# A change to a kernel

A Trainium2 kernel in raw Bass. Each change is traced through the code before it is run; then its result is given, and at the end why.

## The inputs

From the reference program:

~~~python
kernel_name = 'mk_gnn_resnorm_d2_gnn_r32_9d88b7'
~~~

The reference program's inputs, by name, type and shape:

~~~text
x: float32 [3125, 256]
src: int32 [50000]
dst: int32 [50000]
edge_type_8: int32 [50000]
L0_gnn_W1l: float32 [256, 256]
L0_gnn_b1l: float32 [256]
L0_gnn_W1r: float32 [256, 256]
L0_gnn_W2l: float32 [256, 256]
L0_gnn_b2l: float32 [256]
L0_gnn_W2r: float32 [256, 256]
L0_gnn_W3l: float32 [256, 256]
L0_gnn_b3l: float32 [256]
L0_gnn_W3r: float32 [256, 256]
L1_gnn_W0: float32 [8, 256, 256]
L1_gnn_b0: float32 [256]
L1_gnn_W1: float32 [8, 256, 256]
L1_gnn_b1: float32 [256]
~~~

## The kernel

This version passes the check below. Parts that the changes do not touch are left out, as marked.

~~~python
from contextlib import ExitStack
import concourse.bass as bass
from concourse import mybir
P = 128
G = 7
LEAD = 3
COUNTS = (2, 4, G, G)
ALL, END = "all", "end"
SLOTS = 4
EPS = 1e-5
def build(nc, x, src, dst, edge_type, sage_w, sage_b, rel_w, rel_b, out, n_edges, n_rel):
    fp32, i32, u32 = mybir.dt.float32, mybir.dt.int32, mybir.dt.uint32
    ALU, ACT, AX = mybir.AluOpType, mybir.ActivationFunctionType, mybir.AxisListType
    n_pad, D = x.shape
    TILES = n_pad // P
    CHUNKS = src.shape[0] // P
    GROUPS = CHUNKS // G
    ROUNDS = GROUPS // SLOTS
    assert CHUNKS == ROUNDS * SLOTS * G and GROUPS <= P and CHUNKS <= 512
    DK = D // P
    CB = -(-CHUNKS // P)
    LAST = CHUNKS - (CB - 1) * P
    SAGE = len(sage_w)
    LAYERS = SAGE + len(rel_w)
    QR = 2
    QN = n_rel // QR
    RH = n_rel // 2
    DW = D + 1
    TB, KB, NB = 5, 2, 3
    assert TILES < 1 << TB and (GROUPS * (TILES - 1) << 2 * TB + NB) < 1 << 24
    ROW = GROUPS + 40
    EXTRA = 2
    X_BANK, TAIL_BANK = 3, 4
    ctx = ExitStack()
    with ctx:
        def sb(name, shape, dt):
            return ctx.enter_context(nc.sbuf_tensor(name, shape, dt))
        def sem(name):
            return ctx.enter_context(nc.semaphore(name))
        h_dram = [nc.dram_tensor(f"h{n}_rows", (n_pad, D), fp32).ap() for n in range(SAGE - 1)]
        x1_dram = nc.dram_tensor("x1_rows", (n_pad, D), fp32).ap()
        rel_dram = [nc.dram_tensor(f"rel{n}_rows", (n_rel, n_pad, D), fp32).ap() for n in range(LAYERS - SAGE)]
        sources = [x, *h_dram] + [r.rearrange("r n d -> (r n) d") for r in rel_dram]
        acc = sb("acc", [P, TILES, DW], fp32)
        right = sb("right", [P, TILES, D], fp32)
# ... lines 46 to 62 left out
        rdeg = sb("rdeg", [P, TILES], fp32)
# ... lines 64 to 71 left out
        plan_i = sb("plan_i", [1, 3, GROUPS], i32)
        words = sb("words", [1, 2, GROUPS], i32)
        counts = sb("counts", [1, 1], i32)
        stats = sb("stats", [P, 6], fp32)
        mv = sb("mv", [P, 2], fp32)
        std = sb("std", [P, 2], fp32)
        x_tile = sb("x_tile", [P, D], fp32)
        xT = sb("xT", [P, D], fp32)
        entry = sb("entry", [P, D], fp32)
        sumsT = sb("sumsT", [P, D], fp32)
        h_new = sb("h_new", [P, D], fp32)
        x_res = sb("x_res", [P, D], fp32)
        turned = sb("turned", [P, D], fp32)
        rel_out = sb("rel_out", [P, 2, RH, D], fp32)
        ps = ctx.enter_context(nc.psum_tensor("ps", [P, 8, 512], fp32))
        ps_x = ps[:, X_BANK, 0:D]
        ps_tail = ps[:, TAIL_BANK, 0:D]
        rel_bank = [(*range(TAIL_BANK + 1, 8), X_BANK)[q % (8 - TAIL_BANK)] for q in range(QN)]
        ps_ends = ps[0:1, X_BANK, 0:3 * GROUPS].rearrange("p (e g) -> p e g", e=3)
        raw_loaded = [sem(f"raw_loaded{k}") for k in range(3)]
        ends_loaded = sem("ends_loaded")
        sage_w_loaded, bias_loaded = sem("sage_w_loaded"), sem("bias_loaded")
        rel_w_loaded = [sem(f"rel_w_loaded{n}") for n in range(LAYERS - SAGE)]
        identity_ready, constants = sem("identity_ready"), sem("constants")
        raw_floated, cols_turned = sem("raw_floated"), sem("cols_turned")
# ... lines 97 to 101 left out
        landed = [[sem(f"landed{s}_{j}") for j in range(G)] for s in range(SLOTS)]
        first_marked, first_summed = sem("first_marked"), sem("first_summed")
        group_over = sem("group_over")
        cleared = sem("cleared")
        extra_marked = [sem(f"extra_marked{n}") for n in range(LAYERS)]
        extra_summed = [sem(f"extra_summed{n}") for n in range(LAYERS)]
        added = [sem(f"added{n}") for n in range(LAYERS)]
        waited = sem("waited")
        x_loaded, x_turned, x_kept = sem("x_loaded"), sem("x_turned"), sem("x_kept")
        deg_clamped, deg_ready = sem("deg_clamped"), sem("deg_ready")
        sums_turned, sums_kept, x_right_ready = sem("sums_turned"), sem("sums_kept"), sem("x_right_ready")
        y_ready, biased, h_ready = sem("y_ready"), sem("biased"), sem("h_ready")
        h_stored = sem("h_stored")
        tile_turned, tile_kept = sem("tile_turned"), sem("tile_kept")
        right_ready, right_kept = sem("right_ready"), sem("right_kept")
        copied = sem("copied")
        rel_ready = sem("rel_ready")
        rel_biased, rel_relu = sem("rel_biased"), sem("rel_relu")
# ... lines 120 to 124 left out
        block = ctx.enter_context(nc.Block())
        def node_rows(dram, t):
            return dram[bass.ds(t * P, P), :]
        def tile_of(buffer, t, width):
            return buffer[:, bass.ds(t, 1), 0:width].rearrange("p a d -> p (a d)")
        def group_cols(cols, g):
            return cols[:, bass.ds(g * -G + (GROUPS - 1) * G, G)]
        def tile_number(k):
            return nc.s_assert_within(k, 0, TILES - 1,
                                      skip_runtime_bounds_check_because="the words hold numbers of tiles only")
        def wait_apart(eng):
            eng.sem_inc(waited, 1)
        def load_word(eng, n, g, bits):
            return eng.snap(eng.value_load(words[0:1, n, bass.ds(g, 1)], min_val=0, max_val=(1 << bits) - 1))
        def bits_of(word, low, width):
            return (word >> low) & ((1 << width) - 1)
        def layer_groups(eng, group, loads_unit, has_second):
            def whole_round(i):
                for s in range(SLOTS):
                    g = SLOTS * i + s
                    if isinstance(g, int) and g < 2:
                        group(g, s, i, 0, None, load_word(eng, 1, g, KB + 2 * TB + 1) if loads_unit else None)
                        continue
                    word = load_word(eng, 1, g, KB + 2 * TB + 1)
                    kind, k = bits_of(word, 0, KB), tile_number(bits_of(word, KB, TB))
                    with eng.If(kind == 1):
                        group(g, s, i, 1, k, word)
                    if has_second:
                        with eng.If(kind == 2):
                            group(g, s, i, 2, k, word)
                        with eng.If(kind == 0):
                            group(g, s, i, 0, None, word)
                    else:
                        with eng.If(kind != 1):
                            group(g, s, i, 0, None, word)
            whole_round(0)
            with eng.Fori(1, ROUNDS - 1) as i:
                whole_round(i)
            whole_round(ROUNDS - 1)
        def units_left(eng, taken, unit_of, has_second):
            with eng.Fori(taken, 2 * TILES) as unit:
                with eng.If((unit & 1) == 0):
                    unit_of(1, tile_number(unit >> 1))
                if has_second:
                    with eng.If((unit & 1) == 1):
                        unit_of(2, tile_number(unit >> 1))
        @block.sync
        def _(sp):
# ... lines 173 to 188 left out
            def load_rel_w(n):
                for k in range(DK):
                    sp.dma_start(w_rel[:, k, :, :],
                                 rel_w[n][:, k * P:(k + 1) * P, :].rearrange("r p o -> p r o")
                                 ).then_inc(rel_w_loaded[n], 16)
            load_rel_w(0)
            def store_h(dram, n, k, t):
                sp.wait_ge(h_ready, n * TILES + k + 1)
                sp.dma_start(node_rows(dram, t), h_new[:, :]).then_inc(
                    out_stored if dram is out else h_stored, 16)
            def store_rels(n, k, t):
                for h in range(2):
                    sp.wait_ge(rel_relu, (n * TILES + k) * 2 + h + 1)
                    sp.dma_start(rel_dram[n][RH * h:RH * (h + 1), bass.ds(t * P, P), :]
                                 .rearrange("r p d -> p r d"), rel_out[:, h, :, :]).then_inc(rel_stored[h], 16)
            sp.dma_start(x_tile[:, :], node_rows(x, TILES - 1)).then_inc(x_loaded, 16)
            with sp.Fori(0, TILES - 1) as k:
                t = sp.snap(k * -1 + (TILES - 1))
                sp.wait_ge(x_turned, k + 1)
                sp.dma_start(x_tile[:, :], node_rows(x, t - 1)).then_inc(x_loaded, 16)
                store_h(h_dram[0], 0, k, t)
            store_h(h_dram[0], 0, TILES - 1, 0)
            for n in range(1, SAGE - 2):
                with sp.Fori(0, TILES) as k:
                    store_h(h_dram[n], n, k, sp.snap(k * -1 + (TILES - 1)))
            n = SAGE - 2
            sp.dma_start(x_res[:, :], node_rows(x, TILES - 1)).then_inc(res_loaded, 16)
            with sp.Fori(0, TILES - 1) as k:
                t = sp.snap(k * -1 + (TILES - 1))
                store_h(h_dram[n], n, k, t)
                sp.wait_ge(res_used, k + 1)
                sp.dma_start(x_res[:, :], node_rows(x, t - 1)).then_inc(res_loaded, 16)
            store_h(h_dram[n], n, TILES - 1, 0)
            n = SAGE - 1
            with sp.Fori(0, TILES) as k:
                t = sp.snap(k * -1 + (TILES - 1))
                store_h(x1_dram, n, k, t)
                store_rels(0, k, t)
            sp.wait_ge(rel_ready, QN * TILES)
            load_rel_w(1)
            with sp.Fori(0, TILES) as k:
                store_rels(1, k, sp.snap(k * -1 + (TILES - 1)))
            sp.wait_ge(h_stored, 16 * (SAGE * TILES + 1))
            sp.wait_ge(res_used, TILES)
            sp.dma_start(x_res[:, :], node_rows(x1_dram, TILES - 1)).then_inc(res_loaded, 16)
            with sp.Fori(0, TILES - 1) as k:
                t = sp.snap(k * -1 + (TILES - 1))
                sp.wait_ge(res_used, TILES + k + 1)
                sp.dma_start(x_res[:, :], node_rows(x1_dram, t - 1)).then_inc(res_loaded, 16)
                store_h(out, SAGE, k, t)
            store_h(out, SAGE, TILES - 1, 0)
# ... lines 240 to 243 left out
        def _(pool):
# ... lines 245 to 259 left out
            for n in range(LAYERS):
                if 0 < n < SAGE:
                    pool.wait_ge(h_stored, 16 * (n * TILES + 1))
                elif n >= SAGE:
                    for h in range(2):
                        pool.wait_ge(rel_stored[h], 16 * ((n - SAGE + 1) * TILES + 1))
                with pool.Fori(0, ROUNDS) as i:
                    for s in range(SLOTS):
                        pool.wait_ge(idx_ready, n * GROUPS + SLOTS * i + s + 1)
                        wait_apart(pool)
                        for j in range(G):
                            pool.indirect_dma_start(
                                out=ring[:, s, j, 0:D], out_offset=None, in_=sources[n],
                                in_offset=bass.IndirectOffsetOnAxis(ap=idx[:, s, j:j + 1], axis=0),
                            ).then_inc(landed[s][j], 16)
        @block.scalar
        def _(act):
            def indices(n, g, s):
                cols = src_cols if n < SAGE else rel_cols
                act.activation(idx[:, s, :], group_cols(cols, g), ACT.Copy).then_inc(idx_ready, 1)
            def keep_turned(n, k):
                act.wait_ge(tile_turned, n * TILES + k + 1)
                if 0 < n < SAGE - 1 or n == SAGE - 1:
                    act.wait_ge(right_ready, min(n, SAGE - 1) * TILES if n == SAGE - 1 else n * TILES + k)
                act.activation(turned[:, :], ps_tail, ACT.Copy).then_inc(tile_kept, 1)
            def clear_tile(t):
                act.activation(tile_of(acc, t, DW), zeros[:, :], ACT.Copy).then_inc(cleared, 1)
            def tail(n, kind, k, over):
                t = None if k is None else k * -1 + (TILES - 1)
                if kind == 1 and n <= SAGE:
                    act.wait_ge(group_over, n * GROUPS + over)
                    act.activation(entry[:, :], tile_of(acc, t, D), ACT.Copy).then_inc(copied, 1)
                if kind == 1 and n == 0:
                    act.wait_ge(x_turned, k + 1)
                    act.activation(xT[:, :], ps_x, ACT.Copy).then_inc(x_kept, 1)
                if kind == 1 and n < SAGE:
                    act.wait_ge(sums_turned, n * TILES + k + 1)
                    act.activation(sumsT[:, :], ps_tail, ACT.Copy).then_inc(sums_kept, 1)
                    if n == 0:
                        act.wait_ge(deg_ready, k + 1)
                        wait_apart(act)
                    clear_tile(t)
                    if n < SAGE - 1:
                        act.wait_ge(biased, n * TILES + k + 1)
                        act.activation(h_new[:, :], h_new[:, :], ACT.Relu).then_inc(h_ready, 1)
                if kind == 1 and n in (SAGE - 1, LAYERS - 1):
                    act.wait_ge(aggregated, (n // SAGE) * TILES + k + 1)
                    act.activation(std[:, 0:1], mv[:, 1:2], ACT.Sqrt, bias=eps[:, :]).then_inc(std_ready, 1)
                if kind == 1 and n == SAGE - 1 or kind == 1 and n == SAGE or kind == 2 and n < SAGE - 1:
                    keep_turned(n, k)
                if kind == 1 and n == SAGE:
                    clear_tile(t)
            act.wait_ge(constants, 6)
            act.activation(first_root[:, :], eps[:, :], ACT.Sqrt)
            act.activation(acc[:, :, :], zeros[:, :].rearrange("p (a d) -> p a d", a=1).to_broadcast([P, TILES, DW]),
                           ACT.Copy).then_inc(cleared, 1)
            act.wait_ge(src_ready, 1)
            for n in range(LAYERS):
                if n > 0:
                    act.wait_ge(group_over, n * GROUPS)
                if n == SAGE:
                    act.wait_ge(rel_cols_ready, 1)
                for s in range(SLOTS):
                    indices(n, s, s)
                if n == 0:
                    act.wait_ge(words_ready, 1)
                def group(g, s, i, kind, k, word, n=n):
                    if not isinstance(g, int) or 1 <= g <= GROUPS - SLOTS:
                        act.wait_ge(group_over, n * GROUPS + g)
                        indices(n, g - 1 + SLOTS, (s - 1) % SLOTS)
                    tail(n, kind, k, g)
# ... lines 331 to 334 left out
        def _(pe):
            def turn(target, source):
                for d in range(DK):
                    last = pe.transpose(target[:, d * P:(d + 1) * P], source[:, d * P:(d + 1) * P], ident[:, :])
                return last
            def multiply(target, source, w, start=True, stop=True):
                for d in range(DK):
                    last = pe.matmul(target, source[:, d * P:(d + 1) * P], w[d],
                                     start=start and d == 0, stop=stop and d == DK - 1)
                return last
            def sage_weights(n, m):
                return [w_sage[:, n, m, d, :] for d in range(DK)]
            def rel_product(m, k, q):
                before = max(p for p in range(-QN, q) if rel_bank[p % QN] == rel_bank[q])
                pe.wait_ge(rel_biased, (m * TILES + k + 1) * QN + before + 1)
                multiply(ps[:, rel_bank[q], :], turned,
                         [w_rel[:, d, q * QR:(q + 1) * QR, :].rearrange("p r o -> p (r o)")
                          for d in range(DK)]).then_inc(rel_ready, 1)
            def turn_new(n, k):
                pe.wait_ge(h_ready, n * TILES + k + 1)
                turn(ps_tail, h_new).then_inc(tile_turned, 1)
            def tail(n, kind, k, j):
                if kind == 1 and n == 0:
                    if j == 0:
                        pe.wait_ge(x_loaded, 16 * (k + 1))
                        pe.wait_ge(right_kept, 2 * k + 1)
                        turn(ps_x, x_tile).then_inc(x_turned, 1)
                    if j == ALL:
                        pe.wait_ge(x_kept, k + 1)
                        multiply(ps_x, xT, sage_weights(0, 1)).then_inc(x_right_ready, 1)
                if kind == 1 and n < SAGE:
                    if j == 2:
                        pe.wait_ge(right_kept, 2 * k + 1 if n == 0 else TILES + n * TILES + (k if n < SAGE - 1 else 0) + 1)
                        pe.wait_ge(copied, n * TILES + k + 1)
                        turn(ps_tail, entry).then_inc(sums_turned, 1)
                    if j == END:
                        pe.wait_ge(sums_kept, n * TILES + k + 1)
                        multiply(ps_tail, sumsT, sage_weights(n, 0)).then_inc(y_ready, 1)
                if kind == 2 and n < SAGE - 1:
                    if j == 2:
                        turn_new(n, k)
                    if j == END:
                        pe.wait_ge(tile_kept, n * TILES + k + 1)
                        multiply(ps_tail, turned, sage_weights(n + 1, 1)).then_inc(right_ready, 1)
                if kind == 2 and n == SAGE - 1:
                    if j == ALL:
                        turn_new(n, k)
                    if j == END:
                        pe.wait_ge(tile_kept, n * TILES + k + 1)
                        for q in range(QN):
                            rel_product(0, k, q)
                if n == SAGE:
                    if kind == 1 and j == 2:
                        pe.wait_ge(copied, n * TILES + k + 1)
                        turn(ps_tail, entry).then_inc(tile_turned, 1)
                    if kind == 1 and j == END:
                        pe.wait_ge(tile_kept, n * TILES + k + 1)
                        rel_product(1, k, 0)
                        rel_product(1, k, 1)
                    if kind == 2 and j in (0, END):
                        rel_product(1, k, 3 if j == END else 2)
            pe.wait_ge(identity_ready, 1)
            for k in range(3):
                pe.wait_ge(raw_floated, k + 1)
                for b in range(CB):
                    n = LAST if b == CB - 1 else P
                    last = pe.transpose(ps[:, k, b * P:b * P + n], raw_f[0:n, k, b, :], ident[0:n, 0:n])
                last.then_inc(cols_turned, 1)
# ... lines 403 to 411 left out
            for n in range(LAYERS):
                if n in (SAGE - 1, SAGE):
                    pe.wait_ge(rel_w_loaded[n - SAGE + 1], 16 * DK)
                if n == 0:
                    pe.wait_ge(sage_w_loaded, 16 * 2 * SAGE)
                def group(g, s, i, kind, k, word, n=n):
                    h = s % 2
                    span_word = load_word(pe, 0, g, 24)
                    before, extra = span_word >> (2 * TB + NB), bits_of(span_word, NB, TB)
                    needed = bits_of(span_word, 0, NB)
                    pe.wait_ge(first_marked, n * GROUPS + g + 1)
                    if n > 0 or not isinstance(g, int) or g >= 2:
                        pe.wait_ge(group_over, n * GROUPS + g - 1)
                    def product(j, start=False, stop=False):
                        pe.wait_ge(landed[s][j], 16 * (n * ROUNDS + i + 1))
                        return pe.matmul(ps[:, h, 0:DW], onehot[:, h, j, :], ring[:, s, j, :],
                                         start=start, stop=stop)
                    for j in range(LEAD, G - 1):
                        product(j, start=j == LEAD)
                        tail(n, kind, k, j - LEAD)
                    with pe.If(needed > 3):
                        product(G - 1)
                        for j in range(LEAD):
                            last = product(j, stop=j == LEAD - 1)
                        last.then_inc(first_summed, 1)
                    with pe.If(needed < 4):
                        for j in range(LEAD):
                            pe.wait_ge(landed[s][j], 16 * (n * ROUNDS + i + 1))
                        product(G - 1, stop=True).then_inc(first_summed, 1)
                    tail(n, kind, k, ALL)
                    with pe.If(extra > 0):
                        with pe.Fori(before + 1, before + extra + 1) as number:
                            pe.wait_ge(extra_marked[n], number)
                            def products(count):
                                for j in range(count):
                                    last = pe.matmul(ps[:, EXTRA, 0:DW], onehot[:, EXTRA, j, :], ring[:, s, j, :],
                                                     start=(j == 0), stop=(j == count - 1))
                                last.then_inc(extra_summed[n], 1)
                            for code, count in enumerate(COUNTS):
                                with pe.If((needed & 3) == code):
                                    products(count)
                    tail(n, kind, k, END)
# ... lines 454 to 456 left out
                    def unit(kind, k, n=n):
                        for j in (*range(G), ALL, END):
                            tail(n, kind, k, j)
                    units_left(pe, taken, unit, True)
        @block.vector
        def _(dve):
            linked = [0]
            def link(ins):
                linked[0] += 1
                ins.then_inc(dve_link, 1)
                dve.wait_ge(dve_link, linked[0])
# ... lines 468 to 498 left out
            dve.scalar_tensor_tensor(ends[:, 2:3], needs[:, 0:1], 2.0, needs[:, 2:3],
                                     op0=ALU.mult, op1=ALU.add).then_inc(ends_found, 1)
            (high, extra, through, before, word, avail, taken_by, change, shifted, other, unit_row, low, needed) = (
                plan[0:1, n, :] for n in range(13))
# ... lines 503 to 524 left out
            link(dve.tensor_scalar(avail[:, 2:GROUPS], rows[0][:, 2:GROUPS], -2.0, 2.0 * (TILES - 1),
                                   op0=ALU.mult, op1=ALU.add))
            link(dve.tensor_tensor_scan(taken_by[:, 1:GROUPS + 1], ones[0:1, 0:GROUPS], avail[:, 0:GROUPS], 0.0,
                                        op0=ALU.add, op1=ALU.min))
            link(dve.tensor_copy(counts[0:1, 0:1], taken_by[:, GROUPS:GROUPS + 1]))
            link(dve.tensor_tensor(change[:, 0:GROUPS], taken_by[:, 1:GROUPS + 1], taken_by[:, 0:GROUPS],
                                   op=ALU.subtract))
            unit_i, tile_i, second_i = (plan_i[0:1, n, :] for n in range(3))
            link(dve.tensor_copy(unit_i, taken_by[:, 0:GROUPS]))
            link(dve.tensor_scalar(tile_i, unit_i, 1, None, op0=ALU.arith_shift_right))
            link(dve.tensor_scalar(second_i, unit_i, 1, None, op0=ALU.bitwise_and))
            link(dve.scalar_tensor_tensor(unit_row[:, 0:GROUPS], tile_i, float(1 << KB), second_i,
                                          op0=ALU.mult, op1=ALU.add))
            link(dve.scalar_tensor_tensor(unit_row[:, 0:GROUPS], unit_row[:, 0:GROUPS], 1.0, change[:, 0:GROUPS],
                                          op0=ALU.add, op1=ALU.mult))
            link(dve.scalar_tensor_tensor(unit_row[:, 0:GROUPS], high[:, 1:GROUPS + 1], float(1 << KB + TB),
                                          unit_row[:, 0:GROUPS], op0=ALU.mult, op1=ALU.add))
            link(dve.tensor_scalar(extra[:, 0:GROUPS], extra[:, 0:GROUPS], 1.0, float(1 << KB + 2 * TB),
                                   op0=ALU.min, op1=ALU.mult))
            link(dve.tensor_tensor(words[0:1, 1, :], extra[:, 1:GROUPS + 1], unit_row[:, 0:GROUPS], op=ALU.add))
            dve.sem_inc(words_ready, 1)
            dve.wait_ge(cols_turned, 3)
            dve.scalar_tensor_tensor(rel_cols[:, :], ps[:, 2, 0:CHUNKS], float(n_pad), src_cols[:, :],
                                     op0=ALU.mult, op1=ALU.add).then_inc(rel_cols_ready, 1)
            dve.wait_ge(dst_masked, 1)
            dve.wait_ge(bias_loaded, 16 * LAYERS)
            def mark(buffer, g, t):
                return dve.tensor_tensor(
                    onehot[:, buffer, :, :],
                    node_row[:, bass.ds(t * P, P)].rearrange("p (a d) -> p a d", a=1).to_broadcast([P, G, P]),
                    group_cols(dst_cols, g).rearrange("p (g a) -> p g a", a=1).to_broadcast([P, G, P]),
                    op=ALU.is_equal)
            def mark_extra(n, g, t):
                mark(EXTRA, g, tile_number(t)).then_inc(extra_marked[n], 1)
            def add(n, bank, t):
                dve.tensor_tensor(tile_of(acc, t, DW), tile_of(acc, t, DW), ps[:, bank, 0:DW],
                                  op=ALU.add).then_inc(added[n], 1)
            def bias_rel_product(m, k, q):
                dve.wait_ge(rel_ready, (m * TILES + k) * QN + q + 1)
                if q % (QN // 2) == 0:
                    dve.wait_ge(rel_stored[2 * q // QN], 16 * (m * TILES + k + 1))
                part = rel_out[:, q * QR // RH, q * QR % RH:q * QR % RH + QR, :]
                dve.tensor_tensor(part, ps[:, rel_bank[q], :].rearrange("p (r d) -> p r d", r=QR),
                                  bias_rel[:, m:m + 1, :].to_broadcast([P, QR, D]),
                                  op=ALU.add).then_inc(rel_biased, 1)
                if q % (QN // 2) == QN // 2 - 1:
                    half = rel_out[:, 2 * q // QN, :, :]
                    dve.wait_ge(rel_biased, (m * TILES + k + 1) * QN + q + 1)
                    dve.tensor_scalar(half, half, 0.0, None, op0=ALU.max).then_inc(rel_relu, 1)
            def layer_norm(m, k, aside):
                done = m * TILES + k + 1
                dve.bn_stats(stats[:, :], h_new[:, :]).then_inc(stats_ready, 1)
                dve.wait_ge(stats_ready, done)
                wait_apart(dve)
                dve.bn_aggr(mv[:, :], stats[:, :]).then_inc(aggregated, 1)
                aside()
                dve.wait_ge(std_ready, done)
                dve.reciprocal(std[:, 1:2], std[:, 0:1]).then_inc(inverse_ready, 1)
                dve.wait_ge(inverse_ready, done)
                dve.tensor_scalar(h_new[:, :], h_new[:, :], mv[:, 0:1], std[:, 1:2],
                                  op0=ALU.subtract, op1=ALU.mult).then_inc(h_ready, 1)
            def tail(n, kind, k, over, aside=lambda: None):
                t = None if k is None else k * -1 + (TILES - 1)
                norm = kind == 1 and n in (SAGE - 1, LAYERS - 1)
                if not norm:
                    aside()
                if kind == 1 and n == 0:
                    factor = rdeg[:, bass.ds(t, 1)]
                    dve.wait_ge(group_over, over)
                    dve.tensor_scalar(factor, acc[:, bass.ds(t, 1), D:DW].rearrange("p a d -> p (a d)"), 1.0, None,
                                      op0=ALU.max).then_inc(deg_clamped, 1)
                    dve.wait_ge(deg_clamped, k + 1)
                    wait_apart(dve)
                    dve.reciprocal(factor, factor).then_inc(deg_ready, 1)
                    dve.wait_ge(x_right_ready, k + 1)
                    dve.tensor_tensor(tile_of(right, t, D), ps_x, bias_sage[:, 0, :],
                                      op=ALU.add).then_inc(right_kept, 1)
                if kind == 1 and n < SAGE:
                    dve.wait_ge(h_stored, 16 * (n * TILES + k + 1))
                    if n == 0:
                        dve.wait_ge(deg_ready, k + 1)
                        dve.wait_ge(right_kept, 2 * k + 2)
                    dve.wait_ge(y_ready, n * TILES + k + 1)
                    dve.scalar_tensor_tensor(h_new[:, :], ps_tail, rdeg[:, bass.ds(t, 1)], tile_of(right, t, D),
                                             op0=ALU.mult, op1=ALU.add).then_inc(biased, 1)
                    if n == SAGE - 1:
                        dve.wait_ge(biased, n * TILES + k + 1)
                        wait_apart(dve)
                        layer_norm(0, k, aside)
                if kind == 2 and n < SAGE - 1:
                    if n == SAGE - 2:
                        dve.wait_ge(res_loaded, 16 * (k + 1))
                        dve.tensor_tensor(x_res[:, :], x_res[:, :], bias_sage[:, n + 1, :],
                                          op=ALU.add).then_inc(res_biased, 1)
                        dve.wait_ge(res_biased, k + 1)
                    dve.wait_ge(right_ready, n * TILES + k + 1)
                    kept = dve.tensor_tensor(tile_of(right, t, D), ps_tail,
                                             x_res[:, :] if n == SAGE - 2 else bias_sage[:, n + 1, :], op=ALU.add)
                    kept.then_inc(right_kept, 1)
                    if n == SAGE - 2:
                        dve.wait_ge(right_kept, TILES + n * TILES + k + 2)
                        dve.sem_inc(res_used, 1)
                if kind == 2 and n == SAGE - 1:
                    for q in range(QN):
                        bias_rel_product(0, k, q)
                if n == SAGE:
                    for q in ([], [0, 1], range(2, QN))[kind]:
                        bias_rel_product(1, k, q)
                if n == LAYERS - 1 and kind == 1:
                    dve.wait_ge(group_over, n * GROUPS + over)
                    dve.wait_ge(res_loaded, 16 * (TILES + k + 1))
                    dve.wait_ge(out_stored, 16 * (k + 1))
                    dve.tensor_tensor(h_new[:, :], tile_of(acc, t, D), x_res[:, :], op=ALU.add).then_inc(res_used, 1)
                    dve.wait_ge(res_used, TILES + k + 1)
                    wait_apart(dve)
                    layer_norm(1, k, aside)
            for n in range(LAYERS):
                span_word = load_word(dve, 0, 0, 24)
                high = bits_of(span_word, NB + TB, TB)
                mark(0, 0, tile_number(high)).then_inc(first_marked, 1)
                with dve.If(bits_of(span_word, NB, TB) > 0):
                    mark_extra(n, 0, high - 1)
                dve.wait_ge(cleared, n * TILES + 1)
                if n == LAYERS - 1:
                    dve.wait_ge(h_stored, 16 * (SAGE * TILES + 1))
                def group(g, s, i, kind, k, word, n=n):
                    h = s % 2
                    span_word = load_word(dve, 0, g, 24)
                    before, extra = span_word >> (2 * TB + NB), bits_of(span_word, NB, TB)
                    high = tile_number(bits_of(span_word, NB + TB, TB))
                    if not (isinstance(g, int) and g == GROUPS - 1):
                        mark(1 - h, g + 1, tile_number(bits_of(word, KB + TB, TB))).then_inc(first_marked, 1)
                    dve.wait_ge(first_summed, n * GROUPS + g + 1)
                    if not (isinstance(g, int) and g == 0):
                        dve.wait_ge(added[n], before + g)
                    add(n, h, high)
                    with dve.If(extra > 0):
                        dve.wait_ge(extra_summed[n], before + 1)
                        dve.wait_ge(added[n], before + g + 1)
                        add(n, EXTRA, tile_number(high - 1))
                        with dve.If(extra > 1):
                            with dve.Fori(before + 2, before + extra + 1) as number:
                                t = high + before - number
                                mark_extra(n, g, t)
                                dve.wait_ge(extra_summed[n], number)
                                dve.wait_ge(added[n], number + g)
                                add(n, EXTRA, tile_number(t))
                    dve.wait_ge(added[n], before + extra + g + 1)
                    dve.sem_inc(group_over, 1)
                    def aside():
                        if not (isinstance(g, int) and g == GROUPS - 1):
                            with dve.If((word >> (KB + 2 * TB)) > 0):
                                mark_extra(n, g + 1, bits_of(word, KB + TB, TB) - 1)
                    tail(n, kind, k, g, aside)
                layer_groups(dve, group, True, n < LAYERS - 1)
                taken = dve.value_load(counts[0:1, 0:1], min_val=0, max_val=2 * TILES - 2)
                def unit(kind, k, n=n):
                    tail(n, kind, k, GROUPS)
                units_left(dve, taken, unit, n < LAYERS - 1)
def kernel(**inputs):
    import numpy as np
# ... lines 686 to 701 left out
    t = {k: nc.dram_tensor(f"in_{k}", a.shape, mybir.dt.from_np(a.dtype), kind="ExternalInput").ap()
         for k, a in arrays.items()}
    out = nc.dram_tensor("out", arrays["x"].shape, mybir.dt.float32, kind="ExternalOutput").ap()
# ... lines 705 to 710 left out
~~~

## The check

Each version is built for the chip and then run in the instruction-level simulator with its race detector on. The run must end, and the outputs must be finite and agree with the reference within bounds. A version can fail by a data race, a semaphore race, a deadlock, NaN or inf, wrong values, a read of memory that it has not written, or a refusal by the build. The simulator fills memory that was never written with NaN and refuses most reads of bytes that still belong to an earlier tile.

## Change 1, to the kernel above

~~~diff
--- before.py
+++ after.py
@@ -80,6 +80,7 @@
         entry = sb("entry", [P, D], fp32)
         sumsT = sb("sumsT", [P, D], fp32)
         h_new = sb("h_new", [P, D], fp32)
+        z_new = sb("z_new", [P, D], fp32)
         x_res = sb("x_res", [P, D], fp32)
         turned = sb("turned", [P, D], fp32)
         rel_out = sb("rel_out", [P, 2, RH, D], fp32)
@@ -110,6 +111,7 @@
         x_loaded, x_turned, x_kept = sem("x_loaded"), sem("x_turned"), sem("x_kept")
         deg_clamped, deg_ready = sem("deg_clamped"), sem("deg_ready")
         sums_turned, sums_kept, x_right_ready = sem("sums_turned"), sem("sums_kept"), sem("x_right_ready")
+        z_ready, z_kept = sem("z_ready"), sem("z_kept")
         y_ready, biased, h_ready = sem("y_ready"), sem("biased"), sem("h_ready")
         h_stored = sem("h_stored")
         tile_turned, tile_kept = sem("tile_turned"), sem("tile_kept")
@@ -143,9 +145,9 @@
                 for s in range(SLOTS):
                     g = SLOTS * i + s
                     if isinstance(g, int) and g < 2:
-                        group(g, s, i, 0, None, load_word(eng, 1, g, KB + 2 * TB + 1) if loads_unit else None)
+                        group(g, s, i, 0, None, load_word(eng, 1, g, KB + 3 * TB + 1) if loads_unit else None)
                         continue
-                    word = load_word(eng, 1, g, KB + 2 * TB + 1)
+                    word = load_word(eng, 1, g, KB + 3 * TB + 1)
                     kind, k = bits_of(word, 0, KB), tile_number(bits_of(word, KB, TB))
                     with eng.If(kind == 1):
                         group(g, s, i, 1, k, word)
@@ -212,13 +214,16 @@
                 with sp.Fori(0, TILES) as k:
                     store_h(h_dram[n], n, k, sp.snap(k * -1 + (TILES - 1)))
             n = SAGE - 2
+            def store_z(k, t):
+                sp.wait_ge(z_kept, k + 1)
+                sp.dma_start(node_rows(h_dram[n], t), z_new[:, :]).then_inc(h_stored, 16)
             sp.dma_start(x_res[:, :], node_rows(x, TILES - 1)).then_inc(res_loaded, 16)
             with sp.Fori(0, TILES - 1) as k:
                 t = sp.snap(k * -1 + (TILES - 1))
-                store_h(h_dram[n], n, k, t)
+                store_z(k, t)
                 sp.wait_ge(res_used, k + 1)
                 sp.dma_start(x_res[:, :], node_rows(x, t - 1)).then_inc(res_loaded, 16)
-            store_h(h_dram[n], n, TILES - 1, 0)
+            store_z(TILES - 1, 0)
             n = SAGE - 1
             with sp.Fori(0, TILES) as k:
                 t = sp.snap(k * -1 + (TILES - 1))
@@ -286,27 +291,32 @@
                 act.activation(tile_of(acc, t, DW), zeros[:, :], ACT.Copy).then_inc(cleared, 1)
             def tail(n, kind, k, over):
                 t = None if k is None else k * -1 + (TILES - 1)
-                if kind == 1 and n <= SAGE:
+                if kind == 1 and n <= SAGE and n != SAGE - 1:
                     act.wait_ge(group_over, n * GROUPS + over)
                     act.activation(entry[:, :], tile_of(acc, t, D), ACT.Copy).then_inc(copied, 1)
                 if kind == 1 and n == 0:
                     act.wait_ge(x_turned, k + 1)
                     act.activation(xT[:, :], ps_x, ACT.Copy).then_inc(x_kept, 1)
-                if kind == 1 and n < SAGE:
+                if kind == 1 and n < SAGE - 1:
                     act.wait_ge(sums_turned, n * TILES + k + 1)
                     act.activation(sumsT[:, :], ps_tail, ACT.Copy).then_inc(sums_kept, 1)
                     if n == 0:
                         act.wait_ge(deg_ready, k + 1)
                         wait_apart(act)
                     clear_tile(t)
-                    if n < SAGE - 1:
-                        act.wait_ge(biased, n * TILES + k + 1)
-                        act.activation(h_new[:, :], h_new[:, :], ACT.Relu).then_inc(h_ready, 1)
+                    act.wait_ge(biased, n * TILES + k + 1)
+                    act.activation(h_new[:, :], h_new[:, :], ACT.Relu).then_inc(h_ready, 1)
                 if kind == 1 and n in (SAGE - 1, LAYERS - 1):
                     act.wait_ge(aggregated, (n // SAGE) * TILES + k + 1)
                     act.activation(std[:, 0:1], mv[:, 1:2], ACT.Sqrt, bias=eps[:, :]).then_inc(std_ready, 1)
-                if kind == 1 and n == SAGE - 1 or kind == 1 and n == SAGE or kind == 2 and n < SAGE - 1:
+                if kind == 1 and n == SAGE - 1:
+                    clear_tile(t)
+                if kind == 1 and n == SAGE or kind == 2 and n < SAGE:
                     keep_turned(n, k)
+                if kind == 2 and n == SAGE - 2:
+                    act.wait_ge(h_stored, 16 * (n * TILES + k + 1))
+                    act.wait_ge(z_ready, k + 1)
+                    act.activation(z_new[:, :], ps_x, ACT.Copy).then_inc(z_kept, 1)
                 if kind == 1 and n == SAGE:
                     clear_tile(t)
             act.wait_ge(constants, 6)
@@ -362,9 +372,9 @@
                     if j == ALL:
                         pe.wait_ge(x_kept, k + 1)
                         multiply(ps_x, xT, sage_weights(0, 1)).then_inc(x_right_ready, 1)
-                if kind == 1 and n < SAGE:
+                if kind == 1 and n < SAGE - 1:
                     if j == 2:
-                        pe.wait_ge(right_kept, 2 * k + 1 if n == 0 else TILES + n * TILES + (k if n < SAGE - 1 else 0) + 1)
+                        pe.wait_ge(right_kept, 2 * k + 1 if n == 0 else (n + 1) * TILES + k + 1)
                         pe.wait_ge(copied, n * TILES + k + 1)
                         turn(ps_tail, entry).then_inc(sums_turned, 1)
                     if j == END:
@@ -375,13 +385,18 @@
                         turn_new(n, k)
                     if j == END:
                         pe.wait_ge(tile_kept, n * TILES + k + 1)
+                        if n == SAGE - 2:
+                            multiply(ps_x, turned, sage_weights(n + 1, 0)).then_inc(z_ready, 1)
                         multiply(ps_tail, turned, sage_weights(n + 1, 1)).then_inc(right_ready, 1)
                 if kind == 2 and n == SAGE - 1:
+                    if j == 1:
+                        pe.wait_ge(right_kept, (n + 1) * TILES + 1)
+                        turn_new(n, k)
                     if j == ALL:
-                        turn_new(n, k)
+                        pe.wait_ge(tile_kept, n * TILES + k + 1)
+                        rel_product(0, k, 0)
                     if j == END:
-                        pe.wait_ge(tile_kept, n * TILES + k + 1)
-                        for q in range(QN):
+                        for q in range(1, QN):
                             rel_product(0, k, q)
                 if n == SAGE:
                     if kind == 1 and j == 2:
@@ -537,11 +552,13 @@
                                           op0=ALU.mult, op1=ALU.add))
             link(dve.scalar_tensor_tensor(unit_row[:, 0:GROUPS], unit_row[:, 0:GROUPS], 1.0, change[:, 0:GROUPS],
                                           op0=ALU.add, op1=ALU.mult))
-            link(dve.scalar_tensor_tensor(unit_row[:, 0:GROUPS], high[:, 1:GROUPS + 1], float(1 << KB + TB),
+            link(dve.scalar_tensor_tensor(unit_row[:, 0:GROUPS], high[:, 2:GROUPS + 2], float(1 << KB + TB),
                                           unit_row[:, 0:GROUPS], op0=ALU.mult, op1=ALU.add))
             link(dve.tensor_scalar(extra[:, 0:GROUPS], extra[:, 0:GROUPS], 1.0, float(1 << KB + 2 * TB),
                                    op0=ALU.min, op1=ALU.mult))
-            link(dve.tensor_tensor(words[0:1, 1, :], extra[:, 1:GROUPS + 1], unit_row[:, 0:GROUPS], op=ALU.add))
+            link(dve.tensor_tensor(unit_row[:, 0:GROUPS], extra[:, 1:GROUPS + 1], unit_row[:, 0:GROUPS], op=ALU.add))
+            link(dve.scalar_tensor_tensor(words[0:1, 1, :], high[:, 1:GROUPS + 1], float(1 << KB + 2 * TB + 1),
+                                          unit_row[:, 0:GROUPS], op0=ALU.mult, op1=ALU.add))
             dve.sem_inc(words_ready, 1)
             dve.wait_ge(cols_turned, 3)
             dve.scalar_tensor_tensor(rel_cols[:, :], ps[:, 2, 0:CHUNKS], float(n_pad), src_cols[:, :],
@@ -571,23 +588,19 @@
                     half = rel_out[:, 2 * q // QN, :, :]
                     dve.wait_ge(rel_biased, (m * TILES + k + 1) * QN + q + 1)
                     dve.tensor_scalar(half, half, 0.0, None, op0=ALU.max).then_inc(rel_relu, 1)
-            def layer_norm(m, k, aside):
+            def layer_norm(m, k):
                 done = m * TILES + k + 1
                 dve.bn_stats(stats[:, :], h_new[:, :]).then_inc(stats_ready, 1)
                 dve.wait_ge(stats_ready, done)
                 wait_apart(dve)
                 dve.bn_aggr(mv[:, :], stats[:, :]).then_inc(aggregated, 1)
-                aside()
                 dve.wait_ge(std_ready, done)
                 dve.reciprocal(std[:, 1:2], std[:, 0:1]).then_inc(inverse_ready, 1)
                 dve.wait_ge(inverse_ready, done)
                 dve.tensor_scalar(h_new[:, :], h_new[:, :], mv[:, 0:1], std[:, 1:2],
                                   op0=ALU.subtract, op1=ALU.mult).then_inc(h_ready, 1)
-            def tail(n, kind, k, over, aside=lambda: None):
+            def tail(n, kind, k, over):
                 t = None if k is None else k * -1 + (TILES - 1)
-                norm = kind == 1 and n in (SAGE - 1, LAYERS - 1)
-                if not norm:
-                    aside()
                 if kind == 1 and n == 0:
                     factor = rdeg[:, bass.ds(t, 1)]
                     dve.wait_ge(group_over, over)
@@ -600,17 +613,23 @@
                     dve.tensor_tensor(tile_of(right, t, D), ps_x, bias_sage[:, 0, :],
                                       op=ALU.add).then_inc(right_kept, 1)
                 if kind == 1 and n < SAGE:
-                    dve.wait_ge(h_stored, 16 * (n * TILES + k + 1))
+                    dve.wait_ge(h_stored, 16 * (n * TILES + (0 if n == SAGE - 2 else k) + 1))
                     if n == 0:
                         dve.wait_ge(deg_ready, k + 1)
                         dve.wait_ge(right_kept, 2 * k + 2)
-                    dve.wait_ge(y_ready, n * TILES + k + 1)
-                    dve.scalar_tensor_tensor(h_new[:, :], ps_tail, rdeg[:, bass.ds(t, 1)], tile_of(right, t, D),
+                    if n < SAGE - 1:
+                        dve.wait_ge(y_ready, n * TILES + k + 1)
+                    else:
+                        dve.wait_ge(group_over, n * GROUPS + over)
+                        dve.wait_ge(tile_turned, n * TILES + k)
+                        wait_apart(dve)
+                    dve.scalar_tensor_tensor(h_new[:, :], ps_tail if n < SAGE - 1 else tile_of(acc, t, D),
+                                             rdeg[:, bass.ds(t, 1)], tile_of(right, t, D),
                                              op0=ALU.mult, op1=ALU.add).then_inc(biased, 1)
                     if n == SAGE - 1:
                         dve.wait_ge(biased, n * TILES + k + 1)
                         wait_apart(dve)
-                        layer_norm(0, k, aside)
+                        layer_norm(0, k)
                 if kind == 2 and n < SAGE - 1:
                     if n == SAGE - 2:
                         dve.wait_ge(res_loaded, 16 * (k + 1))
@@ -637,11 +656,12 @@
                     dve.tensor_tensor(h_new[:, :], tile_of(acc, t, D), x_res[:, :], op=ALU.add).then_inc(res_used, 1)
                     dve.wait_ge(res_used, TILES + k + 1)
                     wait_apart(dve)
-                    layer_norm(1, k, aside)
+                    layer_norm(1, k)
             for n in range(LAYERS):
                 span_word = load_word(dve, 0, 0, 24)
                 high = bits_of(span_word, NB + TB, TB)
                 mark(0, 0, tile_number(high)).then_inc(first_marked, 1)
+                mark(1, 1, tile_number(load_word(dve, 1, 0, KB + 3 * TB + 1) >> (KB + 2 * TB + 1))).then_inc(first_marked, 1)
                 with dve.If(bits_of(span_word, NB, TB) > 0):
                     mark_extra(n, 0, high - 1)
                 dve.wait_ge(cleared, n * TILES + 1)
@@ -652,8 +672,9 @@
                     span_word = load_word(dve, 0, g, 24)
                     before, extra = span_word >> (2 * TB + NB), bits_of(span_word, NB, TB)
                     high = tile_number(bits_of(span_word, NB + TB, TB))
-                    if not (isinstance(g, int) and g == GROUPS - 1):
-                        mark(1 - h, g + 1, tile_number(bits_of(word, KB + TB, TB))).then_inc(first_marked, 1)
+                    alone = kind == 1 and n in (SAGE - 1, LAYERS - 1)
+                    if alone:
+                        tail(n, kind, k, g)
                     dve.wait_ge(first_summed, n * GROUPS + g + 1)
                     if not (isinstance(g, int) and g == 0):
                         dve.wait_ge(added[n], before + g)
@@ -671,11 +692,13 @@
                                 add(n, EXTRA, tile_number(t))
                     dve.wait_ge(added[n], before + extra + g + 1)
                     dve.sem_inc(group_over, 1)
-                    def aside():
-                        if not (isinstance(g, int) and g == GROUPS - 1):
-                            with dve.If((word >> (KB + 2 * TB)) > 0):
-                                mark_extra(n, g + 1, bits_of(word, KB + TB, TB) - 1)
-                    tail(n, kind, k, g, aside)
+                    if not (isinstance(g, int) and g == GROUPS - 1):
+                        with dve.If(bits_of(word, KB + 2 * TB, 1) > 0):
+                            mark_extra(n, g + 1, (word >> (KB + 2 * TB + 1)) - 1)
+                    if not (isinstance(g, int) and g >= GROUPS - 2):
+                        mark(h, g + 2, tile_number(bits_of(word, KB + TB, TB))).then_inc(first_marked, 1)
+                    if not alone:
+                        tail(n, kind, k, g)
                 layer_groups(dve, group, True, n < LAYERS - 1)
                 taken = dve.value_load(counts[0:1, 0:1], min_val=0, max_val=2 * TILES - 2)
                 def unit(kind, k, n=n):
~~~

### Trace

1. The hunks in order, without judgement.
 - Buffers and semaphores: `z_new` [P, D] fp32 is new, and so are `z_ready` and `z_kept`.
 - `layer_groups`: the unit word grows from KB+2*TB+1 = 13 bits to KB+3*TB+1 = 18 bits.
 - sync: in layer SAGE-2 the stores to `h_dram[n]` come from `z_new` on `z_kept`, and still raise `h_stored`.
 - scalar: the `entry`/`copied` copy skips layer SAGE-1, and so does the `sumsT`/`sums_kept` copy. `clear_tile` moves after `std`. `keep_turned` for SAGE-1 moves from kind 1 to kind 2. A copy `z_new` <- `ps_x` is added.
 - tensor: the `sums_turned`/`y_ready` work skips SAGE-1. A product into `ps_x` (bank 3) raises `z_ready`. `turn_new` at SAGE-1 moves to j == 1, and `rel_product(0, k, 0)` to ALL.
 - vector, plan: the word holds `high` of g+2 at bit 7 and `high` of g+1 at bit 13.
 - vector, layers: `aside` is removed. The `h_stored` wait at SAGE-2 loses its k. SAGE-1 reads `acc` in place of `ps_tail`. Marks run two groups ahead. `alone` tails run before `first_summed`.

2. The word. With KB = 2 and TB = 5, kind is in bits 0-1, k in 2-6, high(g+2) in 7-11, the extra flag at bit 12, and high(g+1) in 13-17. Eighteen bits are below 2^24, so fp32 arithmetic is exact. The readers use `bits_of(word, KB + TB, TB)` for g+2, `bits_of(word, KB + 2 * TB, 1)` for the flag and `word >> (KB + 2 * TB + 1)` for g+1. These match. `high[:, 2:GROUPS + 2]` fits a row of GROUPS+40. The line that fills column GROUPS+1 is in lines 503 to 524, left out, so nothing rests on it.

3. Marks. Layer start marks groups 0 and 1 (two increments), and groups g = 0..GROUPS-3 each mark g+2, which makes GROUPS per layer. PE waits `first_marked >= n * GROUPS + g + 1`, so the count agrees. Can `mark(h, g + 2)` overwrite `onehot[:, h]` while group g reads it? The vector engine has passed `dve.wait_ge(first_summed, n * GROUPS + g + 1)`, attached to the group's last product, and the Trainium skill's tensor page says matmuls complete in program order. At a layer's start, buffers 0 and 1 were last read by groups GROUPS-2 and GROUPS-1, both waited for. The EXTRA buffer is marked only after the `extra_summed` waits. Closed.

4. `z_new` and bank 3 in layer SAGE-2. Tile k: PE waits `tile_kept`, writes `ps_x`, raises `z_ready`. ACT waits `h_stored >= 16 * (n * TILES + k + 1)`, meaning store k-1 has landed given the initial 16, then `z_ready`, and writes `z_new`. SP waits `z_kept >= k + 1` and stores. Does PE overwrite `ps_x` for k+1 before ACT has read k? PE waits `tile_kept` for k+1, raised by an ACT instruction issued after the copy of k; the PSUM page calls the ScalarE queue strict FIFO. `store_z` reads `n` when called, while n is still SAGE-2, so it uses `h_dram[SAGE-2]`, the last entry. The algebra holds: a mean of h times W equals a mean of h times W taken per row.

5. `h_new` in SAGE-2 is no longer stored. Who guards its rewrite for k+1? DVE's kind 2 tail of k waits `right_ready`, which follows `tile_kept`, which follows the turn of `h_new`. In SAGE-1, `dve.wait_ge(tile_turned, n * TILES + k)` covers the turn of k-1 and `h_stored` covers the x1 store. Both guards hold.

6. `right_kept` at SAGE-1: PE waits (n+1)*TILES+1 = SAGE*TILES+1. Increments are 2*TILES in layer 0 and TILES in each of layers 1..SAGE-2, total SAGE*TILES, plus the initial one that `2 * k + 1` at k = 0 demands. It is reachable.

7. SAGE-1 tails. `alone` in group g waits `group_over >= n * GROUPS + g`, which DVE raised itself at the end of g-1. ACT's std needs `aggregated`; ACT's clear comes after that, and `aggregated` follows the waited `biased`, so `acc` has been read. `cleared` still rises TILES times in the layer. PE's turn at j == 1 needs `h_ready` from an earlier unit. ACT's kind 2 body for SAGE-1 is entered through lines 331 to 334, left out; they are not judged.

8. Counts of semaphores whose producers were removed from SAGE-1: `copied`, `sums_turned`, `sums_kept`, `y_ready`. The last three are waited on only under `n < SAGE - 1` (ACT, PE, and DVE's `if n < SAGE - 1:` around `y_ready`), with targets n*TILES+k+1 over consecutive layers 0..SAGE-2. They agree.

9. `copied`. The producer is now under `if kind == 1 and n <= SAGE and n != SAGE - 1:`. Layers 0..SAGE-2 give (SAGE-1)*TILES. Layer SAGE-1 gives none. Layer SAGE gives TILES more, so the lifetime total is SAGE*TILES. The consumer in layer SAGE, unchanged, is `pe.wait_ge(copied, n * TILES + k + 1)` with n = SAGE: the first target, at k = 0, is SAGE*TILES + 1. With SAGE = 3 and TILES = 10 as an example, the count enters layer 3 at 20, reaches 21 after the first copy, and the target is 31; the highest value ever is 30.

10. Could an unseen initial increment of `copied` fill the gap? Before the change the total entering layer SAGE was exactly SAGE*TILES and the target for k = 0 was one more, in step with the copy. A gap of TILES cannot come from a seed that the old exact count had room for: such a seed would have let PE read `entry` before its copy in layer 0. The wait cannot be met.

11. Consequence. In layer SAGE, PE stops at the first kind 1 unit, j == 2. The turn into `ps_tail` never runs, so `tile_turned` does not rise and ACT stops in `keep_turned`. The group's `first_summed` never rises, so DVE stops on it, or in `units_left` on `rel_ready`. SP waits in `store_rels(1, ...)`, and Pool runs out of `idx_ready`. No engine other than ACT raises `copied`.

12. Weighing. The marks, `z_new`, bank 3, `h_new` and `acc` close on their waits. The left-out lines are open but not needed. The `copied` target is out of reach on every schedule, so the run is forecast to hang in layer SAGE, before any output is complete.

Verdict before the run: it deadlocks (chance of passing: 3 in 100).

### Result

The version deadlocked.

~~~text
DeadlockException: Deadlock detected!
simulate(): machine quiescent with 11 timeline(s) still parked — deadlock:
  Core 0: PE waits for ACT, ACT waits for PE.
  The program has branches, so an instruction said to be still to come may never run.
  Core 0: PE is stuck at I-17027 (Matmult, kernel.py:348): copied (Sem187) is 51 and must be >= 76. ACT I-3463 (Activation, kernel.py:296) would add 1, but comes 18 instructions after I-3417, where ACT is stuck; 9 more instructions would add to it.
  Core 0: ACT is stuck at I-3417 (Activation, kernel.py:289): tile_turned (Sem183) is 75 and must be >= 76. PE I-17028 (Matmult, kernel.py:348) would add 1, but comes 1 instruction after I-17027, where PE is stuck; 10 more instructions would add to it.
  Core 0: SP is stuck at I-48655 (FusedRegOps, just before kernel.py:204): rel_relu (Sem190) is 50 and must be >= 51. DVE I-40213 (TensorScalarPtr, kernel.py:590) would add 1, but comes 43 instructions after I-50954, where DVE is stuck; 21 more instructions would add to it.
  Core 0: DVE is stuck at I-50954 (FusedRegOps, just after kernel.py:140): first_summed (Sem150) is 170 and mu
~~~

## Trying a fix

Step 9 found it. PE's line reads `copied` 51, wanted 76: with SAGE = 3 and TILES = 25, layers 0 and 1 give 50, layer SAGE one so far. Its target must drop the layer that no longer copies. ACT's `tile_turned` 75 of 76 only follows; the DVE line is cut.

~~~diff
--- before.py
+++ after.py
@@ -401,5 +401,5 @@
                 if n == SAGE:
                     if kind == 1 and j == 2:
-                        pe.wait_ge(copied, n * TILES + k + 1)
+                        pe.wait_ge(copied, (n - 1) * TILES + k + 1)
                         turn(ps_tail, entry).then_inc(tile_turned, 1)
                     if kind == 1 and j == END:
~~~

For tile k of layer SAGE the target becomes 2 * TILES + k + 1, exactly the count after that tile's copy into `entry`, so PE neither hangs nor reads early. `tile_turned`, `tile_kept`, `h_ready` and `cleared` still gain TILES in layer SAGE-1, so their later targets agree. The remaining risk is a second fault in layers SAGE and LAYERS-1, which the run had not finished, chiefly the `alone` tail of the last layer; its printed waits close, so a pass is likely. Chance of passing: 88 in 100.

The patched version passed the check.

The run confirms the recount of `copied`, and that no second fault stops the simulator; the patched version was not run on a chip. The patch cures the fault: PE still waits for its own tile's copy into `entry`. It gives up no overlap and no part of the change. A separate semaphore for layer SAGE's copies, counted from zero, would also do.

## Why change 1 failed

The deciding rule is counting in the code: a `wait_ge` target must not exceed the increments that can precede it. Before the change, the SAGE-1 copies supplied the TILES increments that the layer SAGE target still counts. A chip would hang too: the arithmetic does not depend on the simulator, and the Trainium skill's page on debugging hangs names unsatisfiable semaphore waits as a usual cause. A chip was not run.

The trace in hindsight. Step 9 decided it, with example sizes that the run replaced by its own. The count of 51 also settles the doubt of step 10, because an initial increment would have made it 52 or more. Step 11's chain is confirmed for ACT, SP and DVE; its word on Pool lies outside the printed message.

Steps 2 and 7 leave the fill of the `high` row and the second ACT body open on left-out lines. The patched version shows no failure from either in the simulator. The trace named no second fault, and the run of the patched version showed none.

To carry over. When a change drops one layer's increments of a semaphore that counts over all layers, recount the target of every wait on it, above all in later layers that the diff leaves untouched.
